# A change to a kernel

A Trainium2 kernel in Tile for eight cores. Each change is traced through the code before it is run; then its result is given, and at the end why.

## The inputs

From the reference program:

~~~python
kernel_name = 'mk_macaron_d1_jaxref_r8_36e828'
~~~

The reference program's inputs, by name, type and shape, before any split over the cores:

~~~text
L0_attn_x: bfloat16 [4, 1024, 128]
L0_attn_W_qkv: bfloat16 [128, 128]
L0_attn_W_o: bfloat16 [128, 128]
L0_ffn_ln_g: bfloat16 [128]
L0_ffn_ln_b: bfloat16 [128]
L0_ffn_router_w: bfloat16 [128, 8]
L0_ffn_eg: bfloat16 [8, 128]
L0_ffn_eb: bfloat16 [8, 128]
L0_ffn_W1: bfloat16 [8, 128, 512]
L0_ffn_b1: bfloat16 [8, 512]
L0_ffn_W2: bfloat16 [8, 128, 512]
L0_ffn_b2: bfloat16 [8, 512]
L0_ffn_Wo: bfloat16 [8, 512, 128]
L0_ffn_bo: bfloat16 [8, 128]
~~~

## The kernel

This version passes the check below.

~~~python
import concourse.bass as bass
import concourse.tile as tile
from concourse import mybir
from concourse.dve_ops import TENSOR_ADD_SAT, TENSOR_MUL_SAT
from concourse.libnrt import (
    PhysicalAddress,
    get_dma_mask_from_physical,
    logical_to_physical_core_id,
)
from concourse.kernels.custom_comms.operand import DstId, remote_transfer
A = mybir.ActivationFunctionType
OP = mybir.AluOpType
F32 = mybir.dt.float32
F32R = mybir.dt.float32r
BF = mybir.dt.bfloat16
F16 = mybir.dt.float16
EPS = 1e-5
NE = 8
G8 = [list(range(8))]
ISQ = 1.0 / 8.0**0.5
def input_shard_spec():
    return {
        "L0_attn_x": (("core_a", "core_b"), "hbm", None),
        "L0_attn_W_qkv": ("hbm", None),
    }
def send(tc, cc, sem, target, src, slot, neng, only=None):
    for arm in tc.SwitchCoreId([mybir.EngineType.Pool], n=512):
        rank = arm.logical % 8
        tgt = target(rank)
        if tgt is None:
            continue
        dst = logical_to_physical_core_id(arm.logical - rank + tgt, arm.node_id_4, trn_type="TRN2")
        pa = PhysicalAddress.from_phys(dst)
        mask = get_dma_mask_from_physical(arm.pa.phys, dst)
        engines = [e for e in range(16) if mask >> e & 1]
        engines = engines[(rank * neng) % len(engines):][:neng] if neng < len(engines) else engines
        cc.remote_dma_fused(
            [
                remote_transfer(
                    dst_ids=[DstId(rid=pa.rid, pnc=pa.pnc)],
                    dma_engine_mask=sum(1 << e for e in engines),
                    remote_sem=sem.sem,
                    src=src,
                    dst=slot(rank),
                )
            ]
        )
def kernel(tc, ins, outs):
    nc = tc.nc
    x_in, w_qkv, w_o = ins["L0_attn_x"], ins["L0_attn_W_qkv"], ins["L0_attn_W_o"]
    g_in, b_in, r_in = ins["L0_ffn_ln_g"], ins["L0_ffn_ln_b"], ins["L0_ffn_router_w"]
    eg_in, eb_in = ins["L0_ffn_eg"], ins["L0_ffn_eb"]
    w1_in, b1_in, w2_in, b2_in = ins["L0_ffn_W1"], ins["L0_ffn_b1"], ins["L0_ffn_W2"], ins["L0_ffn_b2"]
    wo_in, bo_in = ins["L0_ffn_Wo"], ins["L0_ffn_bo"]
    out = outs[0]
    with tc.sbuf_pool(name="const", bufs=1) as cp:
        def ct(shape, dt, name):
            return cp.tile(shape, dt, name=name)
        V, P, S, T, Y = nc.vector, nc.gpsimd, nc.scalar, nc.tensor, nc.sync
        DVE, POOL, PE, ACT = mybir.EngineType.DVE, mybir.EngineType.Pool, mybir.EngineType.PE, mybir.EngineType.Activation
        xb = ct([128, 4, 128], BF, "xb")
        Y.dma_start(out=xb[:], in_=x_in[0].rearrange("(p c) d -> p c d", c=4))
        gb = ct([128, 2, 128], BF, "gb")
        S.dma_start(out=gb[:, 0, :], in_=g_in[:].partition_broadcast(128))
        S.dma_start(out=gb[:, 1, :], in_=b_in[:].partition_broadcast(128))
        stage = ct([88, 128], BF, "stage")
        Y.dma_start(out=stage[64:72, :], in_=eg_in[:, :])
        Y.dma_start(out=stage[72:80, :], in_=eb_in[:, :])
        S.dma_start(out=stage[32:64, :], in_=b2_in.rearrange("e (c h) -> (e c) h", h=128))
        Y.dma_start(out=stage[0:32, :], in_=b1_in.rearrange("e (c h) -> (e c) h", h=128))
        rt = ct([128, NE], BF, "rt")
        S.dma_start(out=rt[:], in_=r_in[:, :])
        Y.dma_start(out=stage[80:88, :], in_=bo_in[:, :])
        b1row = ct([128, NE * 4, 128], BF, "b1row")
        wq = ct([64, 128], BF, "wq")
        wot = ct([128, 2, 64], BF, "wot")
        half = Y.partition_id() % 2
        Y.dma_start(out=wq[:], in_=w_qkv[:, :])
        Y.dma_start(out=wot[:, 0, :], in_=w_o[:, bass.ds(half * 64, 64)])
        Y.dma_start(out=wot[:, 1, :], in_=w_o[:, bass.ds(64 - half * 64, 64)])
        mhalf = ct([128, 4], F32, "mhalf")
        warm = ct([128, 1], F32, "warm")
        ident = ct([128, 128], F32, "ident")
        identb = ct([128, 128], BF, "identb")
        identh = ct([128, 128], F16, "identh")
        ones = ct([128, 512], BF, "ones")
        hmask = ct([128, 2], F32, "hmask")
        neg20 = ct([128, 1], F32, "neg20")
        rtf = ct([128, NE], F32, "rtf")
        x0 = ct([128, 4, 128], F32, "x0")
        x1 = ct([128, 4, 128], F32, "x1")
        x2 = ct([128, 4, 128], F32, "x2")
        b2c = ct([128, 32], F32, "b2c")
        b2r = ct([128, 32], F32, "b2r")
        ege = ct([128, 24], F32, "ege")
        wqT = ct([128, 64], BF, "wqT")
        wqp = ct([128, 2, 4, 32], BF, "wqp")
        wotT = ct([64, 2, 128], BF, "wotT")
        every = ct([128, 8, 512], BF, "every")
        va = [ct([128, 4, 8, 32], F16, f"va{hf}") for hf in range(2)]
        res = ct([128, 4, 128], BF, "res")
        gdram = {t: nc.dram_tensor("gates" + t, [NE, 4, 128], F32) for t in "12"}
        def setup_early():
            V.memset(ident[:], 0.0)
            V.memset(warm[:], 0.0)
            V.memset(mhalf[:], -0.5)
            V.memset(neg20[:], -20.0)
            S.activation(warm[:], warm[:], A.Silu)
            P.affine_select(out=ident[:], in_=ident[:], compare_op=OP.not_equal, fill=1.0, base=0, pattern=[[-1, 128]], channel_multiplier=1)
            V.memset(b1row[:], 0.0)
            S.dma_start(out=b1row[0:1], in_=b1_in.rearrange("(o e) (c h) -> o (e c) h", o=1, h=128))
            V.memset(ones[:], 1.0)
            V.tensor_copy(identb[:], ident[:])
            S.copy(x0[:], xb[:])
            S.copy(rtf[:], rt[:])
        def setup_mid(pp):
            st = pp.tile([128, 88], BF, name="st")
            T.transpose(st[:], stage[:], identb[0:88, 0:88])
            V.tensor_copy(ege[:], st[:, 64:88])
            V.tensor_copy(b2r[:], st[:, 32:64])
            V.tensor_scalar(b2c[:], st[:, 32:64], 20.0, None, op0=OP.add)
        def setup_late(pp):
            V.tensor_copy(identh[:], ident[:])
            V.memset(hmask[:], 0.0)
            for k in range(4):
                V.memset(hmask[32 * k : 32 * k + 32, k % 2 : k % 2 + 1], 1.0)
            V.memset(wqp[:], 0.0)
            t12 = pp.tile([128, 256], BF, name="st")
            T.transpose(t12[:, 0:64], wq[:], identb[0:64, 0:64])
            t3 = pp.tile([64, 2, 128], BF, name="st")
            for a in range(2):
                T.transpose(t3[:, a, :], wot[:, a, :], identb[:])
            V.tensor_copy(wqT[:], t12[:, 0:64])
            V.tensor_copy(wqp[:, :, :, 0:8].rearrange("p g k f -> p (g k) f"), wqT[:].rearrange("p (h f) -> p h f", f=8))
            V.tensor_copy(wotT[:], t3[:])
        def bn(mv, src, c, wp):
            bs = wp.tile([128, 6], F32, name=f"bs{c}")
            V.bn_stats(bs[:], src[:, c, :])
            return bs
        def stats(wp, src, tag):
            mv = wp.tile([128, 4, 2], F32, name="mv" + tag)
            bss = []
            for c in range(4):
                bss.append(bn(mv, src, c, wp))
                if c:
                    V.bn_aggr(mv[:, c - 1, :], bss[c - 1][:])
            V.bn_aggr(mv[:, 3, :], bss[3][:])
            return mv
        def rstd(wp, mv, s1, s2, tag):
            v = wp.tile([128, 4], F32, name="v" + tag)
            V.tensor_scalar(v[:], mv[:, :, 1], s1, s2, op0=OP.mult, op1=OP.add)
            r = wp.tile([128, 4], F32, name="r" + tag)
            P.tensor_tensor(r[:], v[:], mhalf[:], op=OP.pow)
            return r
        def load1(w, e, parts="21o"):
            w1, w2, wo = w
            if "2" in parts:
                P.dma_start(out=w2[:, e, :], in_=w2_in[e])
            if "1" in parts:
                P.dma_start(out=w1[:, e, :], in_=w1_in[e])
            if "o" in parts:
                P.dma_start(out=wo[:, e], in_=wo_in[e].rearrange("(c h) d -> h c d", h=128))
        def ffn(xl, xs, acc, tag, w, XD, direct, mv=None):
            first = tag == "1"
            w1, w2, wo = w
            with tc.sbuf_pool(name="f" + tag, bufs=1) as wp, tc.sbuf_pool(name="fw" + tag, bufs=3) as hp, tc.sbuf_pool(name="fy" + tag, bufs=4) as yp_:
                xeT = [wp.tile([128, 512], XD, name=f"xe{e}") for e in range(NE)]
                G = wp.tile([128, NE, 512], F32, name="G")
                accT = wp.tile([128, 512], F32, name="accT")
                gate = wp.tile([128, NE, 4], F32, name="gate")
                with tc.psum_pool(name="py" + tag, bufs=2) as py:
                    with tc.psum_pool(name="pr" + tag, bufs=1) as pp, tc.manual_schedule(engines={DVE, POOL, PE}):
                        if first:
                            setup_early()
                            load1(w, 0)
                            load1(w, 1, "21")
                        mv = stats(wp, xl, "a") if mv is None else mv
                        r = rstd(wp, mv, 1.0 + EPS, EPS * EPS, "a")
                        xf = wp.tile([128, 4, 128], F32, name="xf")
                        xc = wp.tile([128, 4, 128], F32, name="xc")
                        for c in range(4):
                            V.scalar_tensor_tensor(xc[:, c, :], xl[:, c, :], mv[:, c, 0:1], gb[:, 0, :], op0=OP.subtract, op1=OP.mult)
                        if first:
                            setup_mid(pp)
                            load1(w, 1, "o")
                            load1(w, 2, "2")
                        mv2 = wp.tile([128, 4, 2], F32, name="mvb")
                        bss = []
                        for c in range(4):
                            V.scalar_tensor_tensor(xf[:, c, :], xc[:, c, :], r[:, c : c + 1], gb[:, 1, :], op0=OP.mult, op1=OP.add)
                            if c:
                                bss.append(bn(mv2, xf, c - 1, wp))
                        bss.append(bn(mv2, xf, 3, wp))
                        for c in range(4):
                            V.bn_aggr(mv2[:, c, :], bss[c][:])
                        r2 = rstd(wp, mv2, 1.0, EPS, "b")
                        if first:
                            load1(w, 2, "1o")
                            setup_late(pp)
                        z = wp.tile([128, 4, 128], F32, name="z")
                        xT = wp.tile([128, 4, 128], F32, name="xT")
                        zT = wp.tile([128, 512], F32, name="zT")
                        xps = pp.tile([128, 512], F32, name="xps")
                        for c in range(4):
                            T.transpose(xps[:, c * 128 : c * 128 + 128], xf[:, c, :], ident[:])
                        S.copy(xT[:], xps[:].rearrange("p (c t) -> p c t", c=4))
                        def logits(c0):
                            for c in (c0, c0 + 1):
                                T.matmul(lps[:, c, :], xT[:, c, :], rtf[:], start=True, stop=True)
                        zh = [pp.tile([128, 256], F32, name=f"z{b}") for b in range(2)]
                        lps = py.tile([128, 4, NE], F32, name="yp")
                        for c in range(4):
                            if c == 0:
                                logits(0)
                            V.tensor_scalar(z[:, c, :], xf[:, c, :], mv2[:, c, 0:1], r2[:, c : c + 1], op0=OP.subtract, op1=OP.mult)
                            T.transpose(zh[c // 2][:, (c % 2) * 128 : (c % 2) * 128 + 128], z[:, c, :], ident[:])
                            if c == 3:
                                logits(2)
                        V.tensor_scalar(xeT[0][:, 0:256], zh[0][:], ege[:, 0:1], ege[:, 8:9], op0=OP.mult, op1=OP.add)
                        S.activation(xeT[0][:, 256:512], zh[1][:], A.Identity, bias=ege[:, 8:9], scale=ege[:, 0:1])
                        S.copy(zT[:, 0:256], zh[0][:])
                        S.copy(zT[:, 256:512], zh[1][:])
                        for e in range(1, NE):
                            P.tensor_scalar(xeT[e][:], zT[:], ege[:, e : e + 1], ege[:, 8 + e : 9 + e], op0=OP.mult, op1=OP.add)
                            if first and 2 <= e < 7:
                                load1(w, e + 1)
                        if first:
                            P.memset(va[0][:], 1.0)
                            P.memset(va[1][:], 1.0)
                            P.memset(every[:], 0.0)
                        lg = wp.tile([128, 4, NE], F32, name="lg")
                        V.tensor_copy(lg[:], lps[:])
                        top = wp.tile([128, 4, 8], F32, name="top")
                        for c in range(4):
                            V.max(top[:, c, :], lg[:, c, :])
                        d = wp.tile([128, 4], F32, name="d")
                        V.tensor_tensor(d[:], top[:, :, 0], top[:, :, 1], op=OP.subtract)
                        t = wp.tile([128, 4, 1], F32, name="t")
                        S.activation(t[:, :, 0], d[:], A.Tanh, scale=0.5)
                        g2 = wp.tile([128, 4, 1], F32, name="g2")
                        t2 = wp.tile([128, 4, 1], F32, name="t2")
                        a1 = wp.tile([128, 4, NE], F32, name="a1")
                        gv = gate[:].rearrange("p e c -> p c e")
                        V.tensor_tensor(a1[:], lg[:], top[:, :, 1:2].to_broadcast([128, 4, NE]), op=OP.is_ge)
                        V.tensor_tensor(gv, lg[:], top[:, :, 0:1].to_broadcast([128, 4, NE]), op=OP.is_ge)
                        V.tensor_scalar(g2[:], t[:], -0.25, 0.25, op0=OP.mult, op1=OP.add)
                        V.tensor_scalar(t2[:], t[:], 0.5, None, op0=OP.mult)
                        V.tensor_tensor(a1[:], a1[:], g2[:].to_broadcast([128, 4, NE]), op=OP.mult)
                        V.tensor_tensor(gv, gv, t2[:].to_broadcast([128, 4, NE]), op=OP.mult)
                        V.tensor_tensor(gv, gv, a1[:], op=OP.add)
                        gT = py.tile([32, 128], F32, name="yp")
                        T.transpose(gT[:], gate[:].rearrange("p e c -> p (e c)"), ident[:])
                        gS = wp.tile([32, 128], F32, name="gS")
                        V.tensor_copy(gS[:], gT[:])
                        Y.dma_start(out=gdram[tag].rearrange("e c p -> (e c) p"), in_=gS[:])
                        for e in range(NE - 1):
                            Y.dma_start(out=G[:, e], in_=gdram[tag][e].rearrange("c p -> (c p)").partition_broadcast(128))
                    with tc.psum_pool(name="ph" + tag, bufs=3) as pp:
                        bo_ = lambda e, n: ege[:, 16 + e : 17 + e].to_broadcast([128, n])
                        for e in range(NE):
                            tail = e == NE - 1
                            hs = []
                            for j in range(2):
                                p2 = pp.tile([128, 2, 512], F32, name="ph")
                                p1 = pp.tile([128, 2, 512], F32, name="ph")
                                for k in range(2):
                                    c = 2 * j + k
                                    T.matmul(p2[:, k, :], w2[:, e, c * 128 : c * 128 + 128], xeT[e][:], start=True, stop=True)
                                for k in range(2):
                                    c = 2 * j + k
                                    T.matmul(p1[:, k, :], b1row[:, e * 4 + c, :], ones[:], start=True, stop=False)
                                    T.matmul(p1[:, k, :], w1[:, e, c * 128 : c * 128 + 128], xeT[e][:], start=False, stop=True)
                                u = hp.tile([128, 2, 512], F32, name="u")
                                s = hp.tile([128, 2, 512], F32 if first else F16, name="s")
                                h = hp.tile([128, 2, 512], XD, name="h")
                                i = e * 4 + 2 * j
                                if (e, j) in direct:
                                    V.custom_op(TENSOR_ADD_SAT, out=u[:], in0=p2[:], in1=b2r[:, i : i + 2].unsqueeze(2).to_broadcast([128, 2, 512]), s0=20.0, s1=-20.0)
                                    S.activation(s[:], u[:], A.Silu)
                                    V.custom_op(TENSOR_MUL_SAT, out=h[:], in0=s[:], in1=p1[:], s0=1e4, s1=-1e4)
                                else:
                                    for k in range(2):
                                        S.activation(u[:, k, :], p2[:, k, :], A.Relu, bias=b2c[:, i + k : i + k + 1])
                                    v = hp.tile([128, 2, 512], F32 if first else F16, name="v")
                                    for q in [slice(0, 256), slice(256, 512)] if tail and j else [slice(0, 512)]:
                                        S.activation(s[:, :, q], u[:, :, q], A.Silu, bias=neg20[:])
                                        if tail and j:
                                            continue
                                        V.scalar_tensor_tensor(v[:, :, q], s[:, :, q], 20.0, p1[:, :, q], op0=OP.min, op1=OP.mult)
                                        V.tensor_scalar(h[:, :, q], v[:, :, q], 1e4, -1e4, op0=OP.min, op1=OP.max)
                                hs.append(h)
                            if tail:
                                break
                            yp = py.tile([128, 512], F32, name="yp")
                            for c in range(4):
                                T.matmul(yp[:], wo[:, e, c, :], hs[c // 2][:, c % 2, :], start=(c == 0), stop=(c == 3))
                            yc = yp_.tile([128, 512], F32, name="yc")
                            V.custom_op(TENSOR_ADD_SAT, out=yc[:], in0=yp[:], in1=bo_(e, 512), s0=1e4, s1=-1e4)
                            dst = accT if e == 0 else yc
                            with tc.manual_schedule(engines={POOL}):
                                for q in [slice(0, 256), slice(256, 512)] if e == NE - 2 else [slice(0, 512)]:
                                    P.tensor_tensor(dst[:, q], yc[:, q], G[:, e, q], op=OP.mult)
                                    if e:
                                        P.tensor_tensor(accT[:, q], accT[:, q], yc[:, q], op=OP.add)
                        e = NE - 1
                        base = [pp.tile([128, 2, 512], F32, name="ph") for _ in range(2)]
                        yps = [py.tile([128, 512], F32, name="yp") for _ in range(2)]
                        ycs = [yp_.tile([128, 512], F32, name="yc") for _ in range(2)]
                        sb = [yp_.tile([128, 256], F32, name="sb") for _ in range(2)]
                        qs = [slice(0, 256), slice(256, 512)]
                        def wo_mm(b, cs):
                            for c in cs:
                                T.matmul(yps[b][:, 0:256], wo[:, e, c, :], hs[c // 2][:, c % 2, qs[b]], start=(c == 0), stop=(c == 3))
                        def old(b):
                            for k in range(2):
                                c = 2 * b + k
                                o = base[b][:, 0, 128 * k : 128 * k + 128]
                                T.matmul(o, ident[:], xs[:, c, :], start=True, stop=False)
                                T.matmul(o, accT[:, 128 * c : 128 * c + 128], ident[:], is_transpose=True, start=False, stop=True)
                            S.copy(sb[b][:], base[b][:, 0, 0:256])
                        def new(b):
                            for k in range(2):
                                T.transpose(base[b][:, 1, 128 * k : 128 * k + 128], ycs[b][:, 128 * k : 128 * k + 128], ident[:])
                            for k in range(2):
                                c = 2 * b + k
                                V.scalar_tensor_tensor(acc[:, c, :], base[b][:, 1, 128 * k : 128 * k + 128], gate[:, e, c : c + 1], sb[b][:, 128 * k : 128 * k + 128], op0=OP.mult, op1=OP.add)
                        with tc.manual_schedule(engines={PE, DVE}):
                            for b in range(2):
                                wo_mm(b, (0, 1))
                            for q in qs:
                                V.scalar_tensor_tensor(v[:, :, q], s[:, :, q], 20.0, p1[:, :, q], op0=OP.min, op1=OP.mult)
                                V.tensor_scalar(h[:, :, q], v[:, :, q], 1e4, -1e4, op0=OP.min, op1=OP.max)
                            for b in range(2):
                                wo_mm(b, (2, 3))
                                V.custom_op(TENSOR_ADD_SAT, out=ycs[b][:, 0:256], in0=yps[b][:, 0:256], in1=bo_(e, 256), s0=1e4, s1=-1e4)
                                old(b)
                            for b in range(2):
                                new(b)
        with tc.sbuf_pool(name="wt1", bufs=1) as w1p:
            wts = [w1p.tile([128, NE, 512], F32R, name="w1"), w1p.tile([128, NE, 512], F32R, name="w2"), w1p.tile([128, NE, 4, 128], F32R, name="wo")]
            ffn(xb, x0, x1, "1", wts, F32R, {(0, 0), (3, 0)})
        with tc.sbuf_pool(name="wt2", bufs=1) as w2p:
            wtb = [w2p.tile([128, NE, 512], BF, name="w1b"), w2p.tile([128, NE, 512], BF, name="w2b"), w2p.tile([128, NE, 4, 128], BF, name="wob")]
            with tc.sbuf_pool(name="att", bufs=1) as ap, tc.sbuf_pool(name="ep", bufs=1) as ep, tc.sbuf_pool(name="fin", bufs=2) as fp:
                n1 = ap.tile([128, 4, 128], F16, name="n1")
                nT = ap.tile([128, 512], F16, name="nT")
                nTo = ap.tile([128, 512], F16, name="nTo")
                S.activation(warm[:], x1[:, 0, 0:1], A.Exp, scale=0.0)
                with tc.psum_pool(name="pn", bufs=1) as pp, tc.manual_schedule(engines={DVE}):
                    mv = stats(ap, x1, "q")
                    r = rstd(ap, mv, 1.0, EPS, "q")
                    nmr = ap.tile([128, 4], F32, name="nmr")
                    for c in (0, 2):
                        V.tensor_scalar(n1[:, c, :], x1[:, c, :], mv[:, c, 0:1], r[:, c : c + 1], op0=OP.subtract, op1=OP.mult)
                        if c == 0:
                            V.scalar_tensor_tensor(nmr[:], mv[:, :, 0], -1.0, r[:], op0=OP.mult, op1=OP.mult)
                    for c in (1, 3):
                        S.activation(n1[:, c, :], x1[:, c, :], A.Identity, bias=nmr[:, c : c + 1], scale=r[:, c : c + 1])
                    for b in range(2):
                        nps = pp.tile([128, 256], F16, name=f"n{b}")
                        for c in range(2):
                            T.transpose(nps[:, c * 128 : c * 128 + 128], n1[:, 2 * b + c, :], identh[:])
                        if b:
                            S.copy(nT[:, 256:512], nps[:])
                        else:
                            V.tensor_copy(nT[:, 0:256], nps[:])
                with tc.collective(replica_groups=G8, shared_outs=[nTo[:]], sems=1, alternate_barrier_sems=True) as cc:
                    send(tc, cc, cc.sems[0], lambda r: r ^ 1, nT[:], lambda r: nTo[:], 16)
                    cc.wait_inc(cc.sems[0], 16, acquire=[nTo[:]])
                qT = [[ap.tile([128, 512], F16, name=f"qT{g}{hf}") for hf in range(2)] for g in range(2)]
                qz = [[ap.tile([128, 2, 512], F16, name=f"qz{g}{hf}") for hf in range(2)] for g in range(2)]
                at = ap.tile([128, 2, 4, 64], F16, name="at")
                ato = ap.tile([128, 4, 64], F16, name="ato")
                with tc.psum_pool(name="pS", bufs=2) as pS, tc.psum_pool(name="pT", bufs=1) as pT, tc.psum_pool(name="pO", bufs=1) as pO:
                    def project_q0():
                        w = wqp[:, 0].rearrange("p k f -> p (k f)")
                        for b in range(2):
                            q = slice(256 * b, 256 * b + 256)
                            qp = pO.tile([128, 512], F32, name=f"O{b}")
                            T.matmul(qp[:, 0:256], w, nT[:, q], start=True, stop=True)
                            if b:
                                S.copy(qT[0][0][:, q], qp[:, 0:256])
                            else:
                                V.tensor_copy(qT[0][0][:, q], qp[:, 0:256])
                        for q in (slice(0, 128), slice(128, 512)):
                            for par in range(2):
                                V.tensor_scalar(qz[0][0][:, par, q], qT[0][0][:, q], hmask[:, par : par + 1], None, op0=OP.mult)
                    def project_q(hf, nt, g):
                        qp = pO.tile([128, 512], F32, name="O0")
                        nc.tensor.matmul(qp[:], wqp[:, g].rearrange("p k f -> p (k f)"), nt[:], start=True, stop=True)
                        nc.vector.tensor_copy(qT[g][hf][:], qp[:])
                        for par in range(2):
                            nc.vector.tensor_scalar(qz[g][hf][:, par, :], qT[g][hf][:], hmask[:, par : par + 1], None, op0=OP.mult)
                    def project_v(hf, nt):
                        vp = pO.tile([128, 4, 64], F32, name="O1")
                        for c in range(4):
                            nc.tensor.matmul(vp[:, c, :], nt[:, c * 128 : c * 128 + 128], wqT[:], start=True, stop=True)
                        nc.vector.tensor_copy(va[hf][:, :, :, 0:8], vp[:].rearrange("p c (h f) -> p c h f", f=8))
                    def unit(g, E, i, lo, hi, kp):
                        hj = lo // 512
                        S = pS.tile([128, 2, 512], F32, name="S")
                        for k in range(2):
                            nc.tensor.matmul(
                                S[:, k, 0 : hi - lo],
                                qz[g][i // 4][64 * k : 64 * k + 64, kp, 128 * (i % 4) : 128 * (i % 4) + 128],
                                qT[g][hj][64 * k : 64 * k + 64, lo - 512 * hj : hi - 512 * hj],
                                start=True,
                                stop=True,
                                tile_position=(64 * k, 0),
                            )
                        nc.scalar.activation(E[i // 2][hj][:, i % 2, kp::2, lo - 512 * hj : hi - 512 * hj], S[:, :, 0 : hi - lo], A.Exp, scale=ISQ)
                    def flip(E, i, hj):
                        js = [jj for jj in range(4 * hj, 4 * hj + 4) if jj > i]
                        T = pT.tile([128, 2, 16, 64], BF, name="T")
                        for b in range(4 * len(js)):
                            jj, k = js[b // 4], b % 4
                            for r in range(2):
                                nc.tensor.transpose(
                                    T[:, r, b, :],
                                    E[i // 2][hj][64 * r : 64 * r + 64, i % 2, k, 128 * (jj % 4) : 128 * (jj % 4) + 128],
                                    identb[64 * r : 64 * r + 64, 64 * r : 64 * r + 64],
                                    tile_position=(64 * r, 0),
                                )
                        for jp in sorted({jj // 2 for jj in js}):
                            sub = [jj for jj in js if jj // 2 == jp]
                            b0, nb, p0 = 4 * js.index(sub[0]), 4 * len(sub), sub[0] % 2
                            nc.vector.tensor_copy(
                                E[jp][i // 4][:, p0:2, :, 128 * (i % 4) : 128 * (i % 4) + 128].rearrange("p j k (r q) -> p (j k) r q", r=2),
                                T[:, :, b0 : b0 + nb, :].rearrange("p r b q -> p b r q"),
                            )
                    def av(g, E, O, i, nh, first, last):
                        for k in range(4):
                            nc.tensor.matmul(
                                O[32 * k : 32 * k + 32, :],
                                va[i // 4][:, i % 4, 4 * g + k, :],
                                E[i // 2][nh][:, i % 2, k, :],
                                start=first,
                                stop=last,
                                tile_position=(0, 32 * k),
                                skip_group_check=True,
                            )
                    def finish1(g, O):
                        Os = fp.tile([128, 512], F32, name="Os")
                        nc.vector.tensor_copy(Os[:], O[:])
                        return Os
                    def finish2(g, Os, nh):
                        D = pO.tile([128, 4, 4, 32], F32, name=f"O{nh}")
                        for c in range(4):
                            nc.tensor.transpose(D[:, c].rearrange("p k f -> p (k f)"), Os[:, 128 * c : 128 * c + 128], ident[:])
                        rc = fp.tile([128, 4, 4, 1], F32, name="rc")
                        nc.vector.reciprocal(rc[:], D[:, :, :, 8:9])
                        nc.vector.tensor_tensor(
                            at[:, nh, :, 32 * g : 32 * g + 32].rearrange("p c (k f) -> p c k f", f=8),
                            D[:, :, :, 0:8],
                            rc[:].to_broadcast([128, 4, 4, 8]),
                            op=OP.mult,
                        )
                    HI = range(4, 8)
                    TA = [(i, 128 * i, 512) for i in range(4)]
                    TB = [(i, 512, 1024) for i in range(4)]
                    TC = [(i, 128 * i, 1024) for i in HI]
                    Es, Os_ = {}, {}
                    def tiles(g):
                        if g not in Es:
                            Es[g] = [[ep.tile([128, 2, 4, 512], BF, name=f"E{i}_{h}") for h in range(2)] for i in range(4)]
                            Os_[g] = [None, None]
                        return Es[g]
                    def do_av(g, i, nh, first, last):
                        if first:
                            Os_[g][nh] = pO.tile([128, 512], F32, name=f"O{nh}")
                        av(g, Es[g], Os_[g][nh], i, nh, first, last)
                        if last:
                            Os_[g][nh] = finish1(g, Os_[g][nh])
                    def do_f2(g, nh):
                        finish2(g, Os_[g][nh], nh)
                        if (g, nh) == (1, 1):
                            with tc.collective(replica_groups=G8, shared_outs=[ato[:]], sems=1, alternate_barrier_sems=True) as cc:
                                send(tc, cc, cc.sems[0], lambda r: r ^ 1, at[:, 1].rearrange("p c f -> p (c f)"), lambda r: ato[:].rearrange("p c f -> p (c f)"), 16)
                                cc.wait_inc(cc.sems[0], 16, acquire=[ato[:]])
                    order = [(0, s, "A") for s in TA] + [(0, s, "B") for s in TB] + [(0, s, "C") for s in TC]
                    order += [(1, s, "B") for s in TB] + [(1, s, "C") for s in TC] + [(1, s, "A") for s in TA]
                    left = {(g, nh): 8 for g in range(2) for nh in range(2)}
                    avq, f2q = [], []
                    def push(n, g, i, nh):
                        k = left[g, nh]
                        left[g, nh] -= 1
                        avq.append((n, g, i, nh, k == 8, k == 1))
                    def avstep(n, m):
                        while m and avq and avq[0][0] <= n:
                            _, g, i, nh, first, last = avq.pop(0)
                            while first and any(f[2] == nh for f in f2q):
                                do_f2(*f2q.pop(0)[1:])
                            do_av(g, i, nh, first, last)
                            if last:
                                f2q.append((n + 1, g, nh))
                            m -= 1
                    def f2step(n):
                        while f2q and f2q[0][0] <= n:
                            do_f2(*f2q.pop(0)[1:])
                    proj = {0: (project_v, 0, nT), 1: (project_q, 1, nTo, 0), 2: (project_v, 1, nTo), 3: (project_q, 0, nT, 1), 4: (project_q, 1, nTo, 1)}
                    with tc.manual_schedule(engines={PE, DVE, ACT}):
                        project_q0()
                        flips = []
                        for n, (g, (i, lo, hi), kind) in enumerate(order):
                            E = tiles(g)
                            unit(g, E, i, lo, hi, 0)
                            unit(g, E, i, lo, hi, 1)
                            f2step(n)
                            avstep(n, 2)
                            while flips:
                                flip(*flips.pop(0))
                            if n == 6:
                                for b, wb in enumerate(wtb):
                                    V.tensor_copy(wb[:].rearrange("p e h -> p (e h)" if b < 2 else "p e c d -> p (e c d)")[:, 0:1], E[0][0][:, 0, 0, 0:1])
                                Y.dma_start(out=wtb[1][:], in_=w2_in.rearrange("e d h -> d e h"))
                                Y.dma_start(out=wtb[0][:], in_=w1_in.rearrange("e d h -> d e h"))
                                for e in range(NE):
                                    Y.dma_start(out=wtb[2][:, e], in_=wo_in[e].rearrange("(c h) d -> h c d", h=128))
                            if n in proj:
                                proj[n][0](*proj[n][1:])
                            if hi // 128 > i + 1:
                                flips.append((E, i, lo // 512))
                            push(max(n + 1, 5), g, i, 0 if kind == "A" else 1)
                            if kind == "B" and i == 3:
                                for m in HI:
                                    push(n + 2, g, m, 0)
                        n = len(order)
                        for f in flips:
                            flip(*f)
                        g, i, nh = avq.pop()[1:4]
                        avstep(n + 9, 99)
                        av(g, Es[g], Os_[g][nh], i, nh, False, True)
                        Ol, Os = Os_[g][nh], fp.tile([128, 512], F32, name="Os")
                        oT = pT.tile([64, 8, 256], F16, name="T")
                        for c in range(4):
                            T.transpose(oT[:, c, 0:128], ato[:, c, :], identh[:])
                        aTo = ap.tile([64, 4, 128], F16, name="aTo")
                        S.copy(aTo[:], oT[:, 0:4, 0:128])
                        op = [pS.tile([128, 2, 512], F32, name="S") for _ in range(2)]
                        for c in range(4):
                            T.matmul(op[c // 2][:, c % 2, 0:128], aTo[:, c, :], wotT[:, 1, :], start=True, stop=False)
                        D = pT.tile([128, 2, 512], F32, name="T")
                        aT = ap.tile([64, 4, 128], F16, name="aT")
                        for b in range(2):
                            V.tensor_copy(Os[:, 256 * b : 256 * b + 256], Ol[:, 256 * b : 256 * b + 256])
                            for c in range(2):
                                T.transpose(D[:, b, 128 * c : 128 * c + 128], Os[:, 256 * b + 128 * c : 256 * b + 128 * c + 128], ident[:])
                        tps = []
                        for b in range(2):
                            Db = D[:, b, 0:256].rearrange("p (c k f) -> p c k f", c=2, k=4)
                            rc = fp.tile([128, 2, 4, 1], F32, name=f"rc{b}")
                            V.reciprocal(rc[:], Db[:, :, :, 8:9])
                            V.tensor_tensor(
                                at[:, nh, 2 * b : 2 * b + 2, 32 * g : 32 * g + 32].rearrange("p c (k f) -> p c k f", f=8),
                                Db[:, :, :, 0:8],
                                rc[:].to_broadcast([128, 2, 4, 8]),
                                op=OP.mult,
                            )
                            tp = pO.tile([64, 2, 128], F16, name=f"O{1 - b}")
                            tps.append(tp)
                            for c in range(2):
                                T.transpose(tp[:, c, :], at[:, nh, 2 * b + c, :], identh[:])
                        for b in range(2):
                            if b:
                                S.copy(aT[:, 2:4], tps[b][:])
                            else:
                                V.tensor_copy(aT[:, 0:2], tps[b][:])
                            for c in (2 * b, 2 * b + 1):
                                T.matmul(op[b][:, c % 2, 0:128], aT[:, c, :], wotT[:, 0, :], start=False, stop=True)
                        for c in range(4):
                            V.tensor_tensor(x2[:, c, :], op[c // 2][:, c % 2, 0:128], x1[:, c, :], op=OP.add)
                            if c == 0:
                                S.activation(warm[:], x2[:, 0, 0:1], A.Silu)
            ffn(x2, x2, res, "2", wtb, F16, {(0, 0), (2, 0), (4, 0), (6, 0)})
        with tc.collective(replica_groups=G8, shared_outs=[every[:]], sems=2, alternate_barrier_sems=True) as cc:
            for b in range(2):
                sem = cc.sems[b]
                for arm in tc.SwitchCoreId([mybir.EngineType.Pool], n=512):
                    rank = arm.logical % 8
                    dst = logical_to_physical_core_id(arm.logical - rank, arm.node_id_4, trn_type="TRN2")
                    pa = PhysicalAddress.from_phys(dst)
                    mask = get_dma_mask_from_physical(arm.pa.phys, dst)
                    engines = [e for e in range(16) if mask >> e & 1][:8]
                    cc.remote_dma_fused(
                        [
                            remote_transfer(
                                dst_ids=[DstId(rid=pa.rid, pnc=pa.pnc)],
                                dma_engine_mask=sum(1 << e for e in engines),
                                remote_sem=sem.sem,
                                src=res[:, 2 * b : 2 * b + 2].rearrange("p c d -> p (c d)"),
                                dst=every[:, rank, 256 * b : 256 * b + 256],
                            )
                        ]
                    )
            for arm in tc.SwitchCoreId([mybir.EngineType.Pool], n=512):
                if arm.logical % 8 == 0:
                    for b in range(2):
                        cc.wait_inc(cc.sems[b], 64, acquire=[every[:, :, 256 * b : 256 * b + 256]])
        for b in range(2):
            nc.sync.dma_start(out=out.rearrange("b (h p c) d -> p (b h) (c d)", h=2, p=128)[:, :, 256 * b : 256 * b + 256], in_=every[:, :, 256 * b : 256 * b + 256])
~~~

## The check

Each version is built for the chip and then run in the instruction-level simulator with its race detector on. The run must end, and the outputs must be finite and agree with the reference within bounds. A version can fail by a data race, a semaphore race, a deadlock, NaN or inf, wrong values, a read of memory that it has not written, or a refusal by the build. The simulator fills memory that was never written with NaN and refuses most reads of bytes that still belong to an earlier tile. Tile gives a tile its slot at its first write; tiles of one tag take their slots in the order in which the code first writes them, while other ready work may be reordered; a deadlock over slots is found when the kernel is built.

## Change 1, to the kernel above

~~~diff
--- before.py
+++ after.py
@@ -18,6 +18,7 @@
 NE = 8
 G8 = [list(range(8))]
 ISQ = 1.0 / 8.0**0.5
+SMAX = 60.0
 def input_shard_spec():
     return {
         "L0_attn_x": (("core_a", "core_b"), "hbm", None),
@@ -471,9 +472,55 @@
                         av(g, Es[g], Os_[g][nh], i, nh, first, last)
                         if last:
                             Os_[g][nh] = finish1(g, Os_[g][nh])
+                    flag = ap.tile([1, 2], mybir.dt.int32, name="flag")
+                    atF = ap.tile([128, 2, 4, 64], F16, name="atF")
+                    okm = ap.tile([128, 4, 64], mybir.dt.uint8, name="okm")
+                    cond = {}
+                    def check_range():
+                        sq = ap.tile([128, 2, 32, 8], F32, name="sq")
+                        for hf in range(2):
+                            vv = va[hf][:, :, :, 0:8].rearrange("p c h f -> p (c h) f")
+                            P.tensor_tensor(sq[:, hf], vv, vv, op=OP.mult)
+                        nrm = ap.tile([128, 64], F32, name="nrm")
+                        V.tensor_reduce(nrm[:], sq[:].rearrange("p a c f -> p (a c) f"), axis=mybir.AxisListType.X, op=OP.add)
+                        top1 = ap.tile([128, 1], F32, name="top1")
+                        V.tensor_reduce(top1[:], nrm[:], axis=mybir.AxisListType.X, op=OP.max)
+                        bad = ap.tile([128, 1], BF, name="bad")
+                        V.tensor_scalar(bad[:], top1[:], ISQ, SMAX, op0=OP.mult, op1=OP.is_gt)
+                        cnt = pT.tile([128, 2, 512], F32, name="T")
+                        T.matmul(cnt[:, 0, 0:1], ones[:, 0:128], bad[:], start=True, stop=True)
+                        V.tensor_copy(flag[:, 0:1], cnt[0:1, 0, 0:1])
+                        V.tensor_copy(okm[:].rearrange("p c f -> p (c f)"), cnt[:, 0, 0:1].to_broadcast([128, 256]))
+                        cond["bad"] = nc.values_load(flag[0:1, 0:1], min_val=0, max_val=128)
+                    def exact_attention():
+                        for nh in range(2):
+                            for c in range(4):
+                                for h in range(8):
+                                    g, k = h // 4, h % 4
+                                    rows = slice(32 * k, 32 * k + 32)
+                                    S_ = pS.tile([128, 2, 512], F32, name="S")
+                                    for hf in range(2):
+                                        T.matmul(S_[:, hf], qT[g][nh][rows, 128 * c : 128 * c + 128], qT[g][hf][rows, :], start=True, stop=True, tile_position=(32 * k, 0))
+                                    mx = fp.tile([128, 2], F32, name="mx")
+                                    V.tensor_reduce(mx[:, 0:1], S_[:].rearrange("p a t -> p (a t)"), axis=mybir.AxisListType.X, op=OP.max)
+                                    V.tensor_scalar(mx[:, 1:2], mx[:, 0:1], -ISQ, None, op0=OP.mult)
+                                    ex = fp.tile([128, 8, 128], BF, name="ex")
+                                    S.activation(ex[:].rearrange("p a t -> p (a t)"), S_[:].rearrange("p a t -> p (a t)"), A.Exp, scale=ISQ, bias=mx[:, 1:2])
+                                    T_ = pT.tile([128, 16, 128], BF, name="T")
+                                    for j in range(8):
+                                        T.transpose(T_[:, j, :], ex[:, j, :], identb[:])
+                                    eT = fp.tile([128, 8, 128], BF, name="eT")
+                                    V.tensor_copy(eT[:], T_[:, 0:8, :])
+                                    o_ = pT.tile([128, 2, 512], F32, name="T")
+                                    for j in range(8):
+                                        T.matmul(o_[:, 0, 0:32], eT[:, j, :], va[j // 4][:, j % 4, h, :], start=(j == 0), stop=(j == 7))
+                                    V.reciprocal(mx[:, 0:1], o_[:, 0, 8:9])
+                                    V.tensor_scalar((atF if nh == 0 else at)[:, nh, c, 8 * h : 8 * h + 8], o_[:, 0, 0:8], mx[:, 0:1], None, op0=OP.mult)
                     def do_f2(g, nh):
                         finish2(g, Os_[g][nh], nh)
                         if (g, nh) == (1, 1):
+                            with tc.If(cond["bad"] > 0):
+                                exact_attention()
                             with tc.collective(replica_groups=G8, shared_outs=[ato[:]], sems=1, alternate_barrier_sems=True) as cc:
                                 send(tc, cc, cc.sems[0], lambda r: r ^ 1, at[:, 1].rearrange("p c f -> p (c f)"), lambda r: ato[:].rearrange("p c f -> p (c f)"), 16)
                                 cc.wait_inc(cc.sems[0], 16, acquire=[ato[:]])
@@ -516,6 +563,8 @@
                                 Y.dma_start(out=wtb[0][:], in_=w1_in.rearrange("e d h -> d e h"))
                                 for e in range(NE):
                                     Y.dma_start(out=wtb[2][:, e], in_=wo_in[e].rearrange("(c h) d -> h c d", h=128))
+                            if n == 7:
+                                check_range()
                             if n in proj:
                                 proj[n][0](*proj[n][1:])
                             if hi // 128 > i + 1:
@@ -556,6 +605,7 @@
                                 rc[:].to_broadcast([128, 2, 4, 8]),
                                 op=OP.mult,
                             )
+                            V.copy_predicated(at[:, nh, 2 * b : 2 * b + 2], okm[:, 0:2], atF[:, nh, 2 * b : 2 * b + 2])
                             tp = pO.tile([64, 2, 128], F16, name=f"O{1 - b}")
                             tps.append(tp)
                             for c in range(2):
~~~

### Trace

1. The hunks, in order.
 - `SMAX = 60.0`: a Python constant.
 - New `ap` tiles: `flag` [1,2] int32, `atF` [128,2,4,64] F16, `okm` [128,4,64] uint8. `check_range` adds `sq`, `nrm`, `top1`, `bad`, uses PSUM tag "T" and a `values_load`. `exact_attention` uses tags "S" and "T" and `fp` tags `mx`, `ex`, `eT`.
 - `do_f2`, for (1,1): `with tc.If(cond["bad"] > 0): exact_attention()` before the collective.
 - The loop calls `check_range()` at n = 7.
 - The tail adds `V.copy_predicated(at[...], okm[:, 0:2], atF[:, nh, ...])` for b = 0, 1.

2. Space. Per partition `atF` is 1024 bytes, `okm` 256, `sq` 2048, `nrm` 256; `ex` and `eT` are 2048 each, doubled, so 8192. The growth is about 12 KiB. The phase holds roughly 34 KiB of constants, 24 KiB of weights, 17 KiB of `att`, 64 KiB of E tiles and 5 KiB of `fin`. The sum is far below 208 KiB. For PSUM, "S" takes 2 x 4096 bytes, "T" 4096, O0 and O1 2048 each: 16 KiB, full before the change. The new tiles, `cnt` 4096, `T_` 16*128*2 = 4096 and `o_` 4096, reuse existing tags at the same size. Space closes.

3. `check_range` at n = 7: are its inputs written? `va[0]` gets columns 0:8 from `project_v(0, nT)` at n = 0 and `va[1]` from `project_v(1, nTo)` at n = 2. Both precede n = 7 in the code, so Tile's dependencies order the GpSimd reads after the VectorE writes. `sq[:, hf]` is [128,32,8], matching `vv`, whose c stride is 256 and h stride 32, so (c h) merges. `P.tensor_tensor` touches SBUF only, as GpSimd must. `nrm` reduces [128,64,8] to [128,64] in F32.

4. `bad` is 0 or 1 in BF. The matmul of `ones[:, 0:128]` with `bad[:]` gives [128,1], the count of bad partitions on every partition. `flag[:, 0:1]` takes partition 0 and `okm` takes the count broadcast over 256 bytes; at most 128 fits in uint8. Only `flag[0:1, 0:1]` is loaded, and it is written. Is tag "T" free? At n = 7 the `while flips` loop has run earlier in the same trip and its PSUM copies to E precede this in VectorE order, so the single slot is released. It closes.

5. `cond["bad"]` is set at n = 7. `order` has 24 entries, and the (1,1) group is first pushed from g = 1, at n = 12 or later, so `do_f2(1,1)` finds the key.

6. Inside the If: operand check. `S_` has K = 32 rows at partition 32k with `tile_position=(32 * k, 0)`; each half writes one 512-column bank. `qT[g][hf]` for all four pairs exists by n = 4. `T_` is consumed by the copy to `eT` before `o_` takes the same slot, so no slot cycle. `eT` BF against `va` F16 is the same mix as in `av`. The writes go to `atF` for nh = 0 and to `at` for nh = 1, so `atF[:, 0]` gets all 64 columns, only when the body runs.

7. When does the body run? The test is the squared head norm times 0.354 above 60, so a squared norm above about 170 over 8 values of a projected normalised row. The unguarded path takes `A.Exp` of the same scores without a maximum and stays finite in the passing version. A score above 88 would overflow F32, so the diagonal scores lie below that. The scale of the drawn `W_qkv` is not printed; ordinary draws make norms of a few tens. The guard is most likely zero, the branch skipped on every core.

8. The tail: `g, i, nh = avq.pop()[1:4]`. The final pushes are the A units with nh = 0, so nh = 0, g = 1. For b = 0 the added line reads `atF[:, 0, 0:2]`, 256 bytes per partition; for b = 1 `atF[:, 0, 2:4]`. Shapes agree: out, mask and data are all [128,2,64].

9. Who writes `atF` before this read? Every use in the diff: the allocation `atF = ap.tile(...)`, the write inside `exact_attention` under the If, and the two reads. There is no memset and no else arm. Tile, tracing at build time, sees a write and gives the slot. At run time with the flag at 0 the write is jumped over and the read is not: `copy_predicated` is outside the If and runs on both paths.

10. Does the mask save it? With `okm` zero, no element of `atF` reaches `at`, so arithmetic results would stay right. But the data operand is still an input of the instruction: the engine streams the whole pattern and only the output is predicated. `att` opens after pool `wt1` (3 x 16384 bytes) and the first `ffn` pools close, at an address that follows the 24 KiB of `wtb`, inside what `wt1` held. So the unwritten bytes of `atF` are former weight-tile bytes, not fresh ones. The check refuses most reads of bytes that still belong to an earlier tile; that applies to this operand read, whether or not the mask selects it.

11. If the branch were taken, would that hide it? Then `atF[:, 0]` is full: nh = 0, c 0..3, h 0..7 give columns 0..63. The read would be covered. It needs every core above the threshold, as a single skipping core still reads unwritten bytes.

12. The neighbours. `at[:, 0, :, 0:32]` is written by `finish2(0, ..)`, columns 32:64 by the division just before, so the predicated copy's destination is fully written. The transposes into `tp` follow it on the same tile and are ordered by Tile. No new wait is removed.

13. Weighing. The probe, mask and branch close on shapes, slots and order. The fault that stands is the unconditional read of `atF`, whose only writer sits in a branch likely skipped. It would be met in the tail of attention, before any output exists. What remains for a pass is a simulator that does not count masked-out lanes as read; a build refusal of the If inside the manual schedule cannot be shown from the lines. The forecast is a read of stale, unwritten bytes.

Verdict before the run: it reads memory that it has not written, or goes out of bounds (chance of passing: 23 in 100).

### Result

The version read memory that it had not written, or went out of bounds.

~~~text
concourse.bass_interp.WorkerFailure: Worker process crashed during simulation: 6 (exit code 1), 7 (exit code 1), 8 (exit code 1)
Worker 6 raised RuntimeError: Attempt to read data for sbuf tensor atF_1346 (id: 174) accessed memory that's potentially conflicting with
- wo_145 (line 341, id: 37)
(The other workers' errors are in this exception's `raised`, and on stderr.)
~~~

## Trying a fix

Steps 9 and 10 already find it: `atF_1346` (id 174) is the data operand of the unconditional `copy_predicated`, and `wo_145` (id 37, line 341) is the former tile whose bytes worker 6 reads. A repair needs a full write of `atF` on both paths, before the branch.

~~~diff
--- before.py
+++ after.py
@@ -475,4 +475,5 @@
                     flag = ap.tile([1, 2], mybir.dt.int32, name="flag")
                     atF = ap.tile([128, 2, 4, 64], F16, name="atF")
+                    P.memset(atF[:], 0.0)
                     okm = ap.tile([128, 4, 64], mybir.dt.uint8, name="okm")
                     cond = {}
~~~

The memset covers all 512 F16 elements per partition outside the If, so both predicated reads find written bytes whether the branch runs or not. Tile orders it after the last use of `wo` and before the branch's writes. No space, PSUM slot or semaphore announcement is added, and GpSimd is outside the manual schedule. The remaining risk is a fault hidden behind this first read, such as the uint8 mask form or the end of the kernel. Chance of passing: 85 in 100.

The patched version passed the check.

The run confirms that the memset cures the refused read and that no second fault shows; the patched version was not run on a chip. It adds one GpSimd write on every core and gives up no part of the change. "needs a full write of `atF`" is false: the tail reads only `atF[:, 0]`, so writing that half would do. Nor need the write stand before the branch: an else arm that writes that half would also leave written bytes on both paths. No printed result shows a core taking the branch, so `exact_attention` is not proven.

## Why change 1 failed

The check's rule decides the case: most reads of bytes that still belong to an earlier tile are refused, that of the data operand of a predicated copy included, whatever the mask selects. A traced write under an If gives the tile its slot but does not fill it when the branch is skipped.

Before the change these lines were safe because the tail used `at` alone, which the division and `finish2` write on every path. On the skipped path `okm` is zero, so by the meaning of a predicated copy no element of `atF` should be kept. On that reading the result does not depend on the zeros: the memset supplies defined bytes, changes no output and only quiets the check. No chip run is shown.

The trace in hindsight. The forecast before the first run was right, and steps 9 and 10 decided it.

Step 11 holds: a taken branch writes columns 0 to 63 of `atF[:, 0]` for all four c, and every core would have to take it to hide the fault. Step 7 rested on a guess about the drawn `W_qkv`, which is not printed; the refusal on worker 6 shows that the branch was skipped there, and says nothing of the cores whose errors are not printed. The doubt left in step 13, that a simulator might not count masked-out lanes as read, is settled: it counts them. Its other doubt, a build refusal of the If, is settled too, since both versions were built and run. The patched version passed with the memset as its only new line.

To carry over. When a change writes a tile only inside a runtime `tc.If` and reads it outside, even as the data of a predicated copy, check that on every path that reaches the read some line has written the bytes it reads, be it an unconditional line or one in each arm.
